# DLRM tower first version: on-chip index build, row gathers, per-group Gram products, and a three-layer MLP interleaved over looped blocks with hand-written semaphores

A Trainium2 kernel in raw Bass, reviewed for correctness before it was run.

## The reference

~~~python
import numpy as np
import jax
import jax.numpy as jnp
def _softmax(x, axis=-1):
    return jax.nn.softmax(x, axis=axis)
def _gelu(x):
    return jax.nn.gelu(x, approximate=True)
def _silu(x):
    return jax.nn.silu(x)
def _sigmoid(x):
    return jax.nn.sigmoid(x)
def _layernorm(x, axis=-1, eps=1e-05):
    m = jnp.mean(x, axis=axis, keepdims=True)
    v = jnp.var(x, axis=axis, keepdims=True)
    return (x - m) / jnp.sqrt(v + eps)
def _scatter_add(tgt, idx, src, axis=0):
    return tgt.at[idx].add(src)
def _segment_sum(src, seg, n):
    return jax.ops.segment_sum(src, seg, n)
kernel_name = 'mk_dlrm_tower_d1_rec_r8_2fca9b'
def setup_inputs(seed: int=0):
    np.random.seed(seed)
    _w = jnp.asarray
    def _rec_inputs():
        import jax
        import jax.numpy as jnp
        _tk = jax.random.key(seed)
        dense_ctx = jax.random.normal(jax.random.fold_in(_tk, 190), (512, 16), jnp.float32)
        ids = jnp.stack([jax.random.randint(jax.random.fold_in(_tk, 200 + f), (512,), 0, v, jnp.int32) for f, v in enumerate([12500, 1000, 1000, 1250, 12500, 12500, 12500, 1000, 12500, 1000, 1250, 1250, 1000, 1250, 1000, 1000, 12500, 1250, 12500, 1250, 12500, 1250, 1250, 1000, 1000, 1250, 1250, 1250, 1250, 1250, 1000, 1000])], axis=1)
        tbl_0 = 0.05 * jax.random.normal(jax.random.fold_in(_tk, 500 + 0), (12500, 256), jnp.float32)
        tbl_1 = 0.05 * jax.random.normal(jax.random.fold_in(_tk, 500 + 1), (1000, 256), jnp.float32)
        tbl_2 = 0.05 * jax.random.normal(jax.random.fold_in(_tk, 500 + 2), (1000, 256), jnp.float32)
        tbl_3 = 0.05 * jax.random.normal(jax.random.fold_in(_tk, 500 + 3), (1250, 256), jnp.float32)
        tbl_4 = 0.05 * jax.random.normal(jax.random.fold_in(_tk, 500 + 4), (12500, 256), jnp.float32)
        tbl_5 = 0.05 * jax.random.normal(jax.random.fold_in(_tk, 500 + 5), (12500, 256), jnp.float32)
        tbl_6 = 0.05 * jax.random.normal(jax.random.fold_in(_tk, 500 + 6), (12500, 256), jnp.float32)
        tbl_7 = 0.05 * jax.random.normal(jax.random.fold_in(_tk, 500 + 7), (1000, 256), jnp.float32)
        tbl_8 = 0.05 * jax.random.normal(jax.random.fold_in(_tk, 500 + 8), (12500, 256), jnp.float32)
        tbl_9 = 0.05 * jax.random.normal(jax.random.fold_in(_tk, 500 + 9), (1000, 256), jnp.float32)
        tbl_10 = 0.05 * jax.random.normal(jax.random.fold_in(_tk, 500 + 10), (1250, 256), jnp.float32)
        tbl_11 = 0.05 * jax.random.normal(jax.random.fold_in(_tk, 500 + 11), (1250, 256), jnp.float32)
        tbl_12 = 0.05 * jax.random.normal(jax.random.fold_in(_tk, 500 + 12), (1000, 256), jnp.float32)
        tbl_13 = 0.05 * jax.random.normal(jax.random.fold_in(_tk, 500 + 13), (1250, 256), jnp.float32)
        tbl_14 = 0.05 * jax.random.normal(jax.random.fold_in(_tk, 500 + 14), (1000, 256), jnp.float32)
        tbl_15 = 0.05 * jax.random.normal(jax.random.fold_in(_tk, 500 + 15), (1000, 256), jnp.float32)
        tbl_16 = 0.05 * jax.random.normal(jax.random.fold_in(_tk, 500 + 16), (12500, 256), jnp.float32)
        tbl_17 = 0.05 * jax.random.normal(jax.random.fold_in(_tk, 500 + 17), (1250, 256), jnp.float32)
        tbl_18 = 0.05 * jax.random.normal(jax.random.fold_in(_tk, 500 + 18), (12500, 256), jnp.float32)
        tbl_19 = 0.05 * jax.random.normal(jax.random.fold_in(_tk, 500 + 19), (1250, 256), jnp.float32)
        tbl_20 = 0.05 * jax.random.normal(jax.random.fold_in(_tk, 500 + 20), (12500, 256), jnp.float32)
        tbl_21 = 0.05 * jax.random.normal(jax.random.fold_in(_tk, 500 + 21), (1250, 256), jnp.float32)
        tbl_22 = 0.05 * jax.random.normal(jax.random.fold_in(_tk, 500 + 22), (1250, 256), jnp.float32)
        tbl_23 = 0.05 * jax.random.normal(jax.random.fold_in(_tk, 500 + 23), (1000, 256), jnp.float32)
        tbl_24 = 0.05 * jax.random.normal(jax.random.fold_in(_tk, 500 + 24), (1000, 256), jnp.float32)
        tbl_25 = 0.05 * jax.random.normal(jax.random.fold_in(_tk, 500 + 25), (1250, 256), jnp.float32)
        tbl_26 = 0.05 * jax.random.normal(jax.random.fold_in(_tk, 500 + 26), (1250, 256), jnp.float32)
        tbl_27 = 0.05 * jax.random.normal(jax.random.fold_in(_tk, 500 + 27), (1250, 256), jnp.float32)
        tbl_28 = 0.05 * jax.random.normal(jax.random.fold_in(_tk, 500 + 28), (1250, 256), jnp.float32)
        tbl_29 = 0.05 * jax.random.normal(jax.random.fold_in(_tk, 500 + 29), (1250, 256), jnp.float32)
        tbl_30 = 0.05 * jax.random.normal(jax.random.fold_in(_tk, 500 + 30), (1000, 256), jnp.float32)
        tbl_31 = 0.05 * jax.random.normal(jax.random.fold_in(_tk, 500 + 31), (1000, 256), jnp.float32)
        _rk = jax.random.fold_in(_tk, 7)
        W_top1 = 0.0441942 * jax.random.normal(jax.random.fold_in(_tk, 801), (512, 512), jnp.float32)
        W_top2 = 0.0441942 * jax.random.normal(jax.random.fold_in(_tk, 802), (512, 256), jnp.float32)
        W_top3 = 0.0625 * jax.random.normal(jax.random.fold_in(_tk, 803), (256, 1), jnp.float32)
        b_top1 = jnp.zeros((512,), jnp.float32)
        b_top2 = jnp.zeros((256,), jnp.float32)
        return (dense_ctx, ids, tbl_0, tbl_1, tbl_2, tbl_3, tbl_4, tbl_5, tbl_6, tbl_7, tbl_8, tbl_9, tbl_10, tbl_11, tbl_12, tbl_13, tbl_14, tbl_15, tbl_16, tbl_17, tbl_18, tbl_19, tbl_20, tbl_21, tbl_22, tbl_23, tbl_24, tbl_25, tbl_26, tbl_27, tbl_28, tbl_29, tbl_30, tbl_31, W_top1, b_top1, W_top2, b_top2, W_top3)
    dense_ctx, ids, tbl_0, tbl_1, tbl_2, tbl_3, tbl_4, tbl_5, tbl_6, tbl_7, tbl_8, tbl_9, tbl_10, tbl_11, tbl_12, tbl_13, tbl_14, tbl_15, tbl_16, tbl_17, tbl_18, tbl_19, tbl_20, tbl_21, tbl_22, tbl_23, tbl_24, tbl_25, tbl_26, tbl_27, tbl_28, tbl_29, tbl_30, tbl_31, W_top1, b_top1, W_top2, b_top2, W_top3 = _rec_inputs()
    def _L0_rec_setup():
        import jax, jax.numpy as jnp
        import numpy as np
        B, N, D = (1024, 32, 256)
        key = jax.random.key(seed)
        x = jax.random.normal(key, (B, N, D), dtype=jnp.float32)
        return {'x': x}
    _L0_rec_all = _L0_rec_setup()
    _L0_rec_in = {k: v for k, v in _L0_rec_all.items() if k in ()}
    del _L0_rec_all
    return {'dense_ctx': dense_ctx, 'ids': ids, 'tbl_0': tbl_0, 'tbl_1': tbl_1, 'tbl_2': tbl_2, 'tbl_3': tbl_3, 'tbl_4': tbl_4, 'tbl_5': tbl_5, 'tbl_6': tbl_6, 'tbl_7': tbl_7, 'tbl_8': tbl_8, 'tbl_9': tbl_9, 'tbl_10': tbl_10, 'tbl_11': tbl_11, 'tbl_12': tbl_12, 'tbl_13': tbl_13, 'tbl_14': tbl_14, 'tbl_15': tbl_15, 'tbl_16': tbl_16, 'tbl_17': tbl_17, 'tbl_18': tbl_18, 'tbl_19': tbl_19, 'tbl_20': tbl_20, 'tbl_21': tbl_21, 'tbl_22': tbl_22, 'tbl_23': tbl_23, 'tbl_24': tbl_24, 'tbl_25': tbl_25, 'tbl_26': tbl_26, 'tbl_27': tbl_27, 'tbl_28': tbl_28, 'tbl_29': tbl_29, 'tbl_30': tbl_30, 'tbl_31': tbl_31, 'W_top1': W_top1, 'b_top1': b_top1, 'W_top2': W_top2, 'b_top2': b_top2, 'W_top3': W_top3}
def reference(dense_ctx, ids, tbl_0, tbl_1, tbl_2, tbl_3, tbl_4, tbl_5, tbl_6, tbl_7, tbl_8, tbl_9, tbl_10, tbl_11, tbl_12, tbl_13, tbl_14, tbl_15, tbl_16, tbl_17, tbl_18, tbl_19, tbl_20, tbl_21, tbl_22, tbl_23, tbl_24, tbl_25, tbl_26, tbl_27, tbl_28, tbl_29, tbl_30, tbl_31, W_top1, b_top1, W_top2, b_top2, W_top3):
    import jax
    import jax.numpy as jnp
    def _L0_rec_ref(x):
        import jax, jax.numpy as jnp
        import numpy as np
        B, N, D = (1024, 32, 256)
        b, n, d = x.shape
        iu, ju = jnp.triu_indices(n, k=1)
        dots = jnp.einsum('bnd,bmd->bnm', x, x)
        return dots[:, iu, ju]
    e = jnp.stack([tbl_0[ids[:, 0]], tbl_1[ids[:, 1]], tbl_2[ids[:, 2]], tbl_3[ids[:, 3]], tbl_4[ids[:, 4]], tbl_5[ids[:, 5]], tbl_6[ids[:, 6]], tbl_7[ids[:, 7]], tbl_8[ids[:, 8]], tbl_9[ids[:, 9]], tbl_10[ids[:, 10]], tbl_11[ids[:, 11]], tbl_12[ids[:, 12]], tbl_13[ids[:, 13]], tbl_14[ids[:, 14]], tbl_15[ids[:, 15]], tbl_16[ids[:, 16]], tbl_17[ids[:, 17]], tbl_18[ids[:, 18]], tbl_19[ids[:, 19]], tbl_20[ids[:, 20]], tbl_21[ids[:, 21]], tbl_22[ids[:, 22]], tbl_23[ids[:, 23]], tbl_24[ids[:, 24]], tbl_25[ids[:, 25]], tbl_26[ids[:, 26]], tbl_27[ids[:, 27]], tbl_28[ids[:, 28]], tbl_29[ids[:, 29]], tbl_30[ids[:, 30]], tbl_31[ids[:, 31]]], axis=1)
    z = _L0_rec_ref(e)
    z = z.reshape(z.shape[0], -1)
    h = jnp.concatenate([z, dense_ctx], axis=1)
    h = jnp.maximum(h @ W_top1 + b_top1, 0.0)
    h = jnp.maximum(h @ W_top2 + b_top2, 0.0)
    y = h @ W_top3
    return y
_drawn_inputs = setup_inputs
def setup_inputs(seed=0):
    import zlib
    import numpy as np
    out = dict(_drawn_inputs(seed))
    spreads = {'b_top1': (0.0, 0.1), 'b_top2': (0.0, 0.1)}
    factors = {}
    for name, (base, spread) in spreads.items():
        noise = np.random.default_rng([zlib.crc32(name.encode()), seed]).standard_normal(out[name].shape)
        drawn = base * np.exp(spread * noise) if base else spread * noise
        out[name] = jnp.asarray(drawn.astype(out[name].dtype))
    for name, factor in factors.items():
        out[name] = (out[name] * factor).astype(out[name].dtype)
    return out
~~~

## The kernel

A first version; none has passed the check yet.

The kernel gathers 128 embedding rows at a time (32 fields of four samples), transposes them on the tensor engine and multiplies each group by itself, so that the 32×32 diagonal blocks hold the pairwise dots. The vector and scalar engines scatter those dots into `z`, laid out so that a host-rearranged `W_top1` with zeros in the unused places replaces the triangular selection. The dense features take the unused j=0 slot. The MLP runs per block of 128 columns inside a loop, and the last block is split in two so that its first half runs in the middle of the last step.

~~~python
from contextlib import ExitStack
import concourse.bass as bass
from concourse import mybir
F32 = mybir.dt.float32
I32 = mybir.dt.int32
ALU = mybir.AluOpType
ACT = mybir.ActivationFunctionType
P = 128
FIELDS = 32
QUADS = P // FIELDS
BATCH = 512
DIM = 256
CHUNKS = DIM // P
GROUPS = BATCH // QUADS
STEP = 16
PAIRS = STEP // 2
HALF = STEP // 2
STEPS = GROUPS // STEP
BLOCK_STEPS = 2
BLOCK = BLOCK_STEPS * STEP * QUADS
LOOPED_BLOCKS = STEPS // BLOCK_STEPS - 1
SMALL = STEP * QUADS
SLOTS = FIELDS // QUADS
H1 = 512
H2 = 256
N1 = H1 // P
N2 = H2 // P
DENSE = 16
def tower_kernel(nc, ids, row_base, tables, dense, w1, w2, vectors, y):
    with ExitStack() as ctx:
        def sb(name, shape, dt=F32):
            return ctx.enter_context(nc.sbuf_tensor(name, shape, dt))
        def psum(name, shape):
            return ctx.enter_context(nc.psum_tensor(name, shape, F32))
        def sem(name):
            return ctx.enter_context(nc.semaphore(name))
        ids_in = sb("ids_in", [P, P], I32)
        ids_t = sb("ids_t", [P, P], I32)
        base_sb = sb("base_sb", [P, 1], I32)
        idx = sb("idx", [P, GROUPS], I32)
        ident = sb("ident", [P, P])
        rows = sb("rows", [P, STEP, DIM])
        xt = sb("xt", [P, 2, 2, DIM])
        z = sb("z", [P, SLOTS, BATCH])
        dense_in = sb("dense_in", [P, P])
        dense_t = sb("dense_t", [P, P])
        w1_sb = sb("w1_sb", [P, SLOTS, H1])
        w2_sb = sb("w2_sb", [P, N1, H2])
        vec_sb = sb("vec_sb", [P, N1 + 2 * N2])
        h1 = sb("h1", [P, N1, BLOCK])
        h2 = sb("h2", [P, N2, BLOCK])
        y_row = sb("y_row", [1, BATCH])
        b1 = vec_sb[:, 0:N1]
        b2 = vec_sb[:, N1:N1 + N2]
        w3 = vec_sb[:, N1 + N2:N1 + 2 * N2]
        xt_ps = psum("xt_ps", [P, 2, 2, DIM])
        gram_ps = psum("gram_ps", [P, 2, HALF, P])
        mlp_ps = psum("mlp_ps", [P, 2, 4, BLOCK])
        y_ps = mlp_ps[0:1, 0, 3, :]
        ids_loaded = sem("ids_loaded")
        base_loaded = sem("base_loaded")
        dense_loaded = sem("dense_loaded")
        w1_loaded = sem("w1_loaded")
        w2_loaded = sem("w2_loaded")
        vec_loaded = sem("vec_loaded")
        ids_turned = sem("ids_turned")
        idx_ready = sem("idx_ready")
        ident_zeroed = sem("ident_zeroed")
        ident_ready = sem("ident_ready")
        dense_turned = sem("dense_turned")
        dense_ready = sem("dense_ready")
        rows_landed = [sem(f"rows_landed_{n}") for n in range(STEP)]
        transposed = sem("transposed")
        xt_dve = sem("xt_dve")
        xt_act = sem("xt_act")
        gram_done = sem("gram_done")
        z_dve = sem("z_dve")
        z_act = sem("z_act")
        h1_done = sem("h1_done")
        h1_act = sem("h1_act")
        h1_dve = sem("h1_dve")
        h2_done = sem("h2_done")
        h2_act = sem("h2_act")
        h2_dve = sem("h2_dve")
        y_done = sem("y_done")
        y_copied = sem("y_copied")
        y_stored = sem("y_stored")
        z_by_quad = z[:].rearrange("p s (g q) -> p q g s", q=QUADS)
        y_by_column = y_row[:].rearrange("o (q r c) -> o c r q", q=QUADS, c=4)
        def copy_dots(copy, quads, first, slot0, count):
            half, at = slot0 // HALF, slot0 % HALF
            for q in quads:
                for jq in range(QUADS):
                    lo = 1 if jq == 0 else 0
                    j0 = FIELDS * q + SLOTS * jq
                    last = copy(
                        z_by_quad[FIELDS * jq:FIELDS * (jq + 1), q, bass.ds(first, count), lo:SLOTS],
                        gram_ps[FIELDS * q:FIELDS * (q + 1), half, at:at + count, j0 + lo:j0 + SLOTS])
            return last
        block = ctx.enter_context(nc.Block())
        @block.sync
        def _(sp):
            sp.dma_start(ids_in[:], ids.rearrange("(p c) f -> p (c f)", c=4)).then_inc(ids_loaded, 16)
            sp.dma_start(dense_in[:], dense.rearrange("(p c) f -> p (c f)", c=4)).then_inc(dense_loaded, 16)
            sp.dma_start(w1_sb[:], w1).then_inc(w1_loaded, 16)
            sp.dma_start(w2_sb[:], w2.rearrange("(k p) n -> p k n", p=P)).then_inc(w2_loaded, 16)
            sp.wait_ge(y_copied, LOOPED_BLOCKS + 2)
            sp.dma_start(y.rearrange("b o -> o b"), y_row[:]).then_inc(y_stored, 16)
            sp.wait_ge(y_stored, 16)
        @block.gpsimd
        def _(pool):
            nc.gpsimd.memset(ident[:], 0.0).then_inc(ident_zeroed, 1)
            pool.wait_ge(ident_zeroed, 1)
            nc.gpsimd.affine_select(out=ident[:], in_=ident[:], compare_op=ALU.not_equal, fill=1.0,
                                    base=0, pattern=[[-1, P]], channel_multiplier=1).then_inc(ident_ready, 1)
            pool.wait_ge(idx_ready, 1)
            for g in range(GROUPS):
                if g >= STEP:
                    pool.wait_ge(transposed, g - STEP + 1)
                pool.indirect_dma_start(rows[:, g % STEP, :], None, tables,
                                        bass.IndirectOffsetOnAxis(idx[:, g:g + 1], 0)
                                        ).then_inc(rows_landed[g % STEP], 16)
        @block.tensor
        def _(pe):
            def transpose_pair(s, p):
                for n in (2 * p, 2 * p + 1):
                    pe.wait_ge(rows_landed[n], 16 * (s + 1))
                    for k in range(CHUNKS):
                        last = nc.tensor.transpose(xt_ps[:, p % 2, n % 2, P * k:P * (k + 1)],
                                                   rows[:, n, P * k:P * (k + 1)], ident[:])
                    last.then_inc(transposed, 1)
            def gram_pair(s, p):
                if p % (HALF // 2) == 0:
                    pe.wait_ge(z_dve, 2 * s + 2 * p // HALF + 1)
                    pe.wait_ge(z_act, 2 * s + 2 * p // HALF + 1)
                pe.wait_ge(xt_act if p % 2 else xt_dve, PAIRS // 2 * s + p // 2 + 1)
                for n in range(2):
                    slot = 2 * p + n
                    for k in range(CHUNKS):
                        x = xt[:, p % 2, n, P * k:P * (k + 1)]
                        last = nc.tensor.matmul(gram_ps[:, slot // HALF, slot % HALF, :], x, x,
                                                start=(k == 0), stop=(k == CHUNKS - 1))
                last.then_inc(gram_done, 1)
            def step(s, middle=None):
                transpose_pair(s, 0)
                for p in range(1, PAIRS):
                    transpose_pair(s, p)
                    gram_pair(s, p - 1)
                    if middle and p == PAIRS // 2:
                        middle()
                gram_pair(s, PAIRS - 1)
            def mlp(b, col, n, halves):
                pe.wait_ge(z_dve, 2 + halves)
                pe.wait_ge(z_act, 2 + halves)
                pe.wait_ge(y_copied, b)
                for m in range(N1):
                    for s in range(SLOTS):
                        last = nc.tensor.matmul(mlp_ps[:, m // 2, m % 2, 0:n],
                                                w1_sb[:, s, P * m:P * (m + 1)],
                                                z[:, s, bass.ds(col, n)],
                                                start=(s == 0), stop=(s == SLOTS - 1))
                    if m % 2:
                        last.then_inc(h1_done, 1)
                for m in range(N2):
                    for k in range(N1):
                        if m == 0 and k % 2 == 0:
                            pe.wait_ge(h1_dve if k else h1_act, b + 1)
                        last = nc.tensor.matmul(mlp_ps[:, m, 2, 0:n], w2_sb[:, k, P * m:P * (m + 1)],
                                                h1[:, k, 0:n], start=(k == 0), stop=(k == N1 - 1))
                    last.then_inc(h2_done, 1)
                for m in range(N2):
                    pe.wait_ge(h2_dve if m else h2_act, b + 1)
                    last = nc.tensor.matmul(y_ps[:, 0:n], w3[:, m:m + 1], h2[:, m, 0:n],
                                            start=(m == 0), stop=(m == N2 - 1))
                last.then_inc(y_done, 1)
            pe.wait_ge(ident_ready, 1)
            pe.wait_ge(dense_ready, 1)
            pe.wait_ge(w1_loaded, 16)
            pe.wait_ge(w2_loaded, 16)
            pe.wait_ge(vec_loaded, 16)
            with pe.Fori(0, LOOPED_BLOCKS) as b:
                with pe.Fori(0, BLOCK_STEPS) as t:
                    step(BLOCK_STEPS * b + t)
                mlp(b, BLOCK * b, BLOCK, 2 * BLOCK_STEPS * b + 2 * BLOCK_STEPS)
            step(STEPS - 2)
            step(STEPS - 1, lambda: mlp(LOOPED_BLOCKS, BATCH - 2 * SMALL, SMALL, 2 * STEPS - 2))
            mlp(LOOPED_BLOCKS + 1, BATCH - SMALL, SMALL, 2 * STEPS)
        @block.vector
        def _(dve):
            dve.wait_ge(ids_loaded, 16)
            nc.vector.transpose(ids_t[:], ids_in[:]).then_inc(ids_turned, 1)
            dve.wait_ge(ids_turned, 1)
            dve.wait_ge(base_loaded, 16)
            nc.vector.tensor_tensor(idx[:], ids_t[:], base_sb[:, 0:1].to_broadcast([P, GROUPS]),
                                    ALU.add).then_inc(idx_ready, 1)
            dve.sem_inc(z_dve, 2)
            dve.wait_ge(dense_loaded, 16)
            nc.vector.transpose(dense_t[:], dense_in[:]).then_inc(dense_turned, 1)
            dve.wait_ge(dense_turned, 1)
            for q in range(QUADS):
                last = nc.vector.tensor_copy(z_by_quad[0:FIELDS, q, :, 0],
                                             dense_t[FIELDS * q:FIELDS * (q + 1), :])
            last.then_inc(dense_ready, 1)
            def copy_pair(s, p):
                dve.wait_ge(transposed, STEP * s + 2 * p + 2)
                nc.vector.tensor_copy(xt[:, 0], xt_ps[:, 0]).then_inc(xt_dve, 1)
            def dots(s, slot0, count):
                dve.wait_ge(gram_done, PAIRS * s + (slot0 + count) // 2)
                return copy_dots(nc.vector.tensor_copy, (0, 1), STEP * s + slot0, slot0, count)
            def step(s, middle=None):
                for p in range(0, PAIRS, 2):
                    copy_pair(s, p)
                    if p == PAIRS // 2:
                        dots(s, 0, HALF).then_inc(z_dve, 1)
                        if middle:
                            middle()
                if middle:
                    dots(s, HALF, HALF // 2)
                    dots(s, HALF + HALF // 2, HALF // 2).then_inc(z_dve, 1)
                else:
                    dots(s, HALF, HALF).then_inc(z_dve, 1)
            def mlp(b, c, r0, n):
                dve.wait_ge(h1_done, 2 * b + 2)
                for m in (2, 3):
                    last = nc.vector.tensor_scalar(h1[:, m, 0:n], mlp_ps[:, 1, m % 2, 0:n],
                                                   b1[:, m:m + 1], 0.0, ALU.add, ALU.max)
                last.then_inc(h1_dve, 1)
                dve.wait_ge(h2_done, 2 * b + 2)
                nc.vector.tensor_scalar(h2[:, 1, 0:n], mlp_ps[:, 1, 2, 0:n], b2[:, 1:2], 0.0,
                                        ALU.add, ALU.max).then_inc(h2_dve, 1)
                dve.wait_ge(y_done, b + 1)
                nc.vector.tensor_copy(
                    y_by_column[:, bass.ds(c, 1), r0:r0 + n // QUADS, :],
                    y_ps[:, 0:n].rearrange("o (c r q) -> o c r q", c=1, q=QUADS)).then_inc(y_copied, 1)
            dve.wait_ge(vec_loaded, 16)
            with dve.Fori(0, LOOPED_BLOCKS) as b:
                with dve.Fori(0, BLOCK_STEPS) as t:
                    step(BLOCK_STEPS * b + t)
                mlp(b, b, 0, BLOCK)
            step(STEPS - 2)
            step(STEPS - 1, lambda: mlp(LOOPED_BLOCKS, LOOPED_BLOCKS, 0, SMALL))
            mlp(LOOPED_BLOCKS + 1, LOOPED_BLOCKS, SMALL // QUADS, SMALL)
        @block.scalar
        def _(act):
            act.dma_start(base_sb[:], row_base).then_inc(base_loaded, 16)
            act.dma_start(vec_sb[:], vectors).then_inc(vec_loaded, 16)
            act.sem_inc(z_act, 2)
            def copy_pair(s, p):
                act.wait_ge(transposed, STEP * s + 2 * p + 2)
                nc.scalar.copy(xt[:, 1], xt_ps[:, 1]).then_inc(xt_act, 1)
            def dots(s, slot0, count):
                act.wait_ge(gram_done, PAIRS * s + (slot0 + count) // 2)
                return copy_dots(nc.scalar.copy, (2, 3), STEP * s + slot0, slot0, count)
            def step(s, middle=None):
                for p in range(1, PAIRS, 2):
                    copy_pair(s, p)
                    if p == PAIRS // 2 - 1:
                        dots(s, 0, HALF).then_inc(z_act, 1)
                        if middle:
                            middle()
                if middle:
                    dots(s, HALF, HALF // 2)
                    dots(s, HALF + HALF // 2, HALF // 2).then_inc(z_act, 1)
                else:
                    dots(s, HALF, HALF).then_inc(z_act, 1)
            def mlp(b, n):
                act.wait_ge(h1_done, 2 * b + 1)
                for m in (0, 1):
                    last = nc.scalar.activation(h1[:, m, 0:n], mlp_ps[:, 0, m, 0:n], ACT.Relu,
                                                bias=b1[:, m:m + 1])
                last.then_inc(h1_act, 1)
                act.wait_ge(h2_done, 2 * b + 1)
                nc.scalar.activation(h2[:, 0, 0:n], mlp_ps[:, 0, 2, 0:n], ACT.Relu,
                                     bias=b2[:, 0:1]).then_inc(h2_act, 1)
            act.wait_ge(vec_loaded, 16)
            with act.Fori(0, LOOPED_BLOCKS) as b:
                with act.Fori(0, BLOCK_STEPS) as t:
                    step(BLOCK_STEPS * b + t)
                mlp(b, BLOCK)
            step(STEPS - 2)
            step(STEPS - 1, lambda: mlp(LOOPED_BLOCKS, SMALL))
            mlp(LOOPED_BLOCKS + 1, SMALL)
def interaction_weights(w_top1):
    import numpy as np
    out = np.zeros((QUADS, FIELDS, SLOTS, w_top1.shape[1]), w_top1.dtype)
    i, j = np.triu_indices(FIELDS, k=1)
    out[j // SLOTS, i, j % SLOTS] = w_top1[:len(i)]
    out[0, :DENSE, 0] = w_top1[len(i):]
    return out.reshape(P, SLOTS, -1)
def kernel(**inputs):
    import numpy as np
    import concourse.bacc as bacc
    from concourse.bass_utils import run_bass_kernel_spmd
    a = {name: np.asarray(x) for name, x in inputs.items()}
    tables = [a[f"tbl_{f}"] for f in range(FIELDS)]
    starts = np.cumsum([0] + [len(t) for t in tables[:-1]]).astype(np.int32)
    dense = np.zeros((BATCH, FIELDS), a["dense_ctx"].dtype)
    dense[:, :DENSE] = a["dense_ctx"]
    arrays = {
        "ids": np.ascontiguousarray(a["ids"]),
        "row_base": np.tile(starts, QUADS).reshape(P, 1),
        "tables": np.concatenate(tables, axis=0),
        "dense": dense,
        "w1": interaction_weights(a["W_top1"]),
        "w2": np.ascontiguousarray(a["W_top2"]),
        "vectors": np.ascontiguousarray(np.concatenate(
            [a[n].reshape(-1, P) for n in ("b_top1", "b_top2", "W_top3")], axis=0).T),
    }
    nc = bacc.Bacc("TRN2", target_bir_lowering=False, num_devices=1)
    args = [nc.dram_tensor(name, x.shape, mybir.dt.from_np(x.dtype), kind="ExternalInput").ap()
            for name, x in arrays.items()]
    y = nc.dram_tensor("y", (BATCH, 1), F32, kind="ExternalOutput").ap()
    tower_kernel(nc, *args, y)
    run = run_bass_kernel_spmd(nc, [arrays], core_ids=[0])
    return run.results[0]["y"]
~~~

## The check

The check is the build for the chip, then a run in the instruction-level simulator with its race detector on. The run must end, and the outputs must be finite and agree with the reference within bounds. The ways it can end:

A. it passes
B. a data race: two accesses to the same memory (SBUF, PSUM or DRAM) that nothing orders, a PSUM bank conflict among them
C. a semaphore race: a wait that different increments can meet, or an increment or clear that is not ordered with a wait and can change what the wait sees
D. deadlock or hang: instructions wait on each other for ever, whether the build finds the cycle, the simulator stops, or the run times out
E. NaN or inf turns up in an output or on the way
F. wrong values: finite, but they differ from the reference by more than the check allows
G. a read of memory that was never written or still holds another tile's data, or an access out of bounds
H. the build refuses the kernel: no space, an operand or instruction that the hardware rules do not allow, or a check of the builder such as low-precision accumulation
I. the chip stops the program with an error

## The review, before the run

**Index and layout.** The Trainium skill's VectorE page says the vector transpose works on independent 32×32 blocks. Partition 32a+f, column g=32c+j of `ids_t` is therefore field f of sample 128a+4j+c. `row_base` repeats per quad, and the sums stay far below 2^24, so even an fp32 add would be exact. `z` column 4g+q follows the same map. `y_row` is viewed as `"o (q r c) -> o c r q"`, index 128q+4r+c, with c=b and r=j. The two small blocks use c=3 with r0=0 and r0=16. All of these agree.

**Weights.** `out[j // SLOTS, i, j % SLOTS]` matches `copy_dots`, which writes partition 32·jq+i, slot j%8. Entries with i≥j get zero weight. Slot 0 of jq=0 is skipped (`lo = 1`) and filled by dense on all 32 rows, 16 of them zero, so `z` has no unwritten byte when it is read.

**rows.** The gather of group g waits `transposed >= g - STEP + 1`, which is the transpose of group g−16. PE waits `16 * (s + 1)` on a semaphore private to the slot, with one DMA in flight per semaphore. Safe.

**xt_ps and xt.** No wait names this reuse, so it deserves scrutiny. PE order is T(p−1), G(p−2), T(p), G(p−1). G(p−2) waits for the copy out of bank p%2 before T(p) writes it. `transposed` for pair p is raised after G(p−2) on the in-order PE, so overwriting `xt[:, p % 2]` is safe. The step boundary keeps the order: G(6), G(7), then T(0). `xt_dve` and `xt_act` rise 4 per step against `4s + p//2 + 1`.

**gram_ps.** Each half is two banks. The credit of 2 makes the waits 2s+1 and 2s+2 equal the previous step's reads of that half. `dots` waits 8s+4 and 8s+8. The last step's split reads wait 8s+6 and 8s+8, with slots 8–11 and 12–15 in different banks. The vector engine reads partitions 0–63 and the scalar engine 64–127; the skill's PSUM page reports different quadrants of one bank as clean. Both k matmuls of a slot finish before the next `start`, so no open group loses its bits.

**mlp_ps.** Layer 1 puts m=0,1 in bank 0 and m=2,3 in bank 1. `h1_act` guards the layer 2 write to bank 0, and `h1_dve` precedes m=1 in bank 1. `h2_act` guards `y_ps` in bank 0, and `y_copied >= b` guards the next block. `h1` and `h2` are rewritten only after a later `h1_done` or `h2_done`, behind PE's reads.

**Counts.** Before `mlp(b)`, z reaches 2+4b+4; the split blocks need 16 and 18. `h1_done` ends at 10 and `y_copied` at 5, which is SP's wait.

**Deadlock in the middle MLP.** PE enters after T(7,4) and G(7,3). The scalar engine enters after copy 3 and `gram_done >= 60`, the vector engine after copy 4 (`transposed >= 122`) and the same 60. All are already issued by PE, so no cycle forms. Meanwhile, dots for columns 448–479 are written while PE reads columns 384–447: disjoint bytes.

**Same-engine hazards.** `ident_zeroed`, `ids_turned` and `dense_turned` cover every read after write on one engine.

**Space, operands and numerics.** PSUM is 2+4+2 banks, exactly eight. SBUF is well under the limit. Partition starts are multiples of 32 and access patterns have at most three free dimensions. Everything but the index build is fp32.

**Least trusted.** The nested `Fori` loops with register-valued waits and `bass.ds` offsets, which the builder must lower. Next is the interleaved `z` writing by two engines at 4-byte granularity, which needs a race detector that is exact about strides.

A 0.75, B 0.06, C 0.03, D 0.03, E 0.01, F 0.03, G 0.02, H 0.06, I 0.01

Forecast: A

## The result

The version passed the check.

## Why

No earlier try and no run with a part left out is shown. The points below are read from the code, the one pass agrees with them, and every slip named is not run.

**`xt_ps` and `xt` without a wait of their own.** PE runs T(p−1), G(p−2), T(p), G(p−1). `pe.wait_ge(xt_act if p % 2 else xt_dve, PAIRS // 2 * s + p // 2 + 1)` in G(p−2) proves that bank p%2 was copied out, and T(p) writes that bank only afterwards. In the other direction, T(p) follows G(p−2) on PE. `transposed` for pair p therefore also says that G(p−2) has read `xt[:, p % 2]`. Starting `gram_pair` one pair later would put T(2) ahead of G(0) and overwrite a bank that may still be in copy.

**The credit in `gram_ps`.** `dve.sem_inc(z_dve, 2)` and `act.sem_inc(z_act, 2)` stand for two halves already free. The waits at p=0 and p=4 come to 2s+1 and 2s+2, which are the counts reached when step s−1 has had its halves 0 and 1 read. With no credit, PE's first `gram_pair` would wait for a count that the vector engine raises only after `dve.wait_ge(gram_done, PAIRS * s + (slot0 + count) // 2)`: a deadlock. With a credit of three, the waits for `2 + halves` in `mlp` would be met one half early, and the looped blocks could read columns of `z` not yet written. `gram_ps` itself would still be covered, because in each engine's program order the reads of a half come before a later copy into `xt` that PE waits for ahead of overwriting that half.

**Bank edges.** One gram slot is 128 floats, so four slots fill one 2 KiB bank and a half is two banks. The last step's split, `dots(s, HALF, HALF // 2)`, waits for 62 pairs and reads slots 8–11 while PE may write slots 12–15 in the next bank. A split after two or six slots would let a reader and PE meet in one bank. The two readers share banks but keep to partitions 0–63 and 64–127.

**The MLP inside step 7.** PE enters it after T(4) and G(3). The vector engine enters after copying pair 4 (122 transposes) and waiting for 60 gram pairs. The scalar engine enters after pair 3 (120) and the same 60. PE has issued all of these before its own MLP. If the scalar engine entered after pair 5, or the vector engine after pair 6, it would wait for a transpose that PE issues only after the MLP, while PE waits there for `h1_act` or `h1_dve`.

**`mlp_ps`.** PE's first layer-2 matmul waits for `h1_act`, so the scalar engine has left bank 0. `h1_dve` comes before m=1 touches bank 1. Swapping those two waits would race on bank 0 and on `h1`. `pe.wait_ge(y_copied, b)` is covered twice: the vector engine copies block b−1's result before the dots that bring `z_dve` to the count `mlp` also waits for.

**Gathers.** A slot's next gather waits for `transposed` to reach g − STEP + 1. Each `rows_landed` semaphore therefore has one DMA in flight, and `16 * (s + 1)` means that this gather landed.

**Values.** `z` is written once per byte. `lo = 1 if jq == 0 else 0` leaves slot 0 of the first quadrant to the dense features. With `lo` always 0, the dots with field 0 would replace them and the result would be wrong. The c, r, q order in `y_by_column` undoes the 32×32 block transpose of the ids.

The pass does not show which of these waits could be dropped, how near the result came to the bounds, or how fast the kernel runs.

## On a chip

Nothing shown ran this kernel on a chip. The vector and scalar engines may read the same `gram_ps` bank at once in different partition quadrants; the Trainium skill's PSUM page reports such pairs as clean when measured, but this kernel's timing and numerics on a chip are not run.

## The review in hindsight

The forecast was right. The deciding step was the attention to `xt_ps`, where no wait names the reuse: the review wrote out "T(p−1), G(p−2), T(p), G(p−1)" and found the copy wait inside G(p−2), then checked the step boundary as well. The second deciding step was giving real thresholds for the MLP in the middle of step 7 (60 gram pairs, 122 transposes) and seeing that PE issues them beforehand.

The review gave `y_copied >= b` as the guard before the next block. That is true, but the wait on `z_dve` already implies it through the vector engine's program order, so that line is not what the safety rests on.

The two places named as least trusted, the nested loops with register-valued waits and the interleaved writes to `z`, both passed the build and the race detector.

## What to carry to other kernels

When a buffer is reused with no wait of its own, write out the producer engine's program order and look for an earlier wait that already proves the last reader finished. Where work for several engines is inserted in the middle of a pipeline step, list what each engine needs before entering it, and check that the producer issues all of that before its own part. When a PSUM read is split while the matmuls go on, count floats per slot and put the split on a bank edge.
